# A change to a kernel

A Trainium2 kernel in raw Bass. Each change is traced through the code before it is run; then its result is given, and at the end why.

## The inputs

From the reference program:

~~~python
kernel_name = 'mk_seq_preln_d2_jaxref_r8_4417a1'
~~~

The reference program's inputs, by name, type and shape:

~~~text
L0_attn_x: float32 [2, 1024, 128]
L0_attn_ln1_g: float32 [2, 128]
L0_attn_ln1_b: float32 [2, 128]
L0_attn_ln2_g: float32 [2, 128]
L0_attn_ln2_b: float32 [2, 128]
L0_attn_wq: float32 [2, 128, 128]
L0_attn_bq: float32 [2, 128]
L0_attn_wk: float32 [2, 128, 128]
L0_attn_bk: float32 [2, 128]
L0_attn_wv: float32 [2, 128, 128]
L0_attn_bv: float32 [2, 128]
L0_attn_wo: float32 [2, 128, 128]
L0_attn_w1: float32 [2, 128, 512]
L0_attn_b1: float32 [2, 512]
L0_attn_w2: float32 [2, 512, 128]
L0_ffn_wqkv: float32 [2, 128, 1536]
L0_ffn_q_scale: float32 [2, 64]
L0_ffn_k_scale: float32 [2, 64]
L0_ffn_wo: float32 [2, 512, 128]
L0_ffn_ln_g: float32 [2, 128]
L0_ffn_ln_b: float32 [2, 128]
L0_ffn_w1: float32 [2, 128, 682]
L0_ffn_b1: float32 [2, 682]
L0_ffn_w2: float32 [2, 341, 128]
L0_ffn_b2: float32 [2, 128]
L1_attn_qkv_w: float32 [128, 384]
L1_attn_qkv_b: float32 [384]
L1_attn_rq_w: float32 [128, 32]
L1_attn_rq_b: float32 [32]
L1_attn_rkv_w: float32 [128, 64]
L1_attn_rkv_b: float32 [64]
L1_attn_rout_w: float32 [32, 128]
L1_attn_rout_b: float32 [128]
L1_attn_out_w: float32 [128, 128]
L1_attn_out_b: float32 [128]
L1_attn_gl_w: float32 [8, 1]
L1_attn_gr_w: float32 [8, 1]
L1_ffn_Wr: float32 [128, 64]
L1_ffn_br: float32 [64]
L1_ffn_Wup: float32 [64, 128, 32]
L1_ffn_bup: float32 [64, 32]
L1_ffn_Wgate: float32 [64, 128, 32]
L1_ffn_bgate: float32 [64, 32]
L1_ffn_Wdown: float32 [64, 32, 128]
L1_ffn_bdown: float32 [64, 128]
~~~

## The kernel

This version passes the check below. Parts that the changes do not touch are left out, as marked.

~~~python
from contextlib import ExitStack
import numpy as np
import concourse.bass as bass
from concourse import mybir
P = 128
T = 2048
SEQ = 1024
NB = T // SEQ
NT = T // P
TPS = SEQ // P
CH = 512
NCH = T // CH
# ... lines 13 to 32 left out
def build(nc, a, out):
    ctx = ExitStack()
    with ctx, nc.allow_non_contiguous_dma(reason="biases as columns, one element per partition"):
# ... lines 36 to 56 left out
        psb = ctx.enter_context(nc.psum_tensor("psb", [P, 8, CH], F32))
# ... lines 58 to 65 left out
        bank = [psb[:, i, :] for i in range(8)]
# ... lines 67 to 69 left out
        with ExitStack() as st:
            xtok = sb("xtok", [P, NT, P], stack=st)
# ... lines 72 to 97 left out
        def layer_norm(tag, src, dst, gain=None, bias=None, loads=None, shift=False, add=None):
# ... lines 99 to 102 left out
            with ExitStack() as st:
                xc = sb(f"{tag}_xc", [P, T], stack=st)
                sq = sb(f"{tag}_sq", [P, T], stack=st)
                rstd = sb(f"{tag}_rstd", [P, NT], stack=st)
# ... lines 107 to 110 left out
                with nc.Block() as block:
# ... lines 112 to 140 left out
                    def _(act):
# ... lines 142 to 149 left out
                        act.activation(rstd[:], psb[:, 4, 0:NT], ACT.Sqrt, bias=eps[:, 0:1]).then_inc(std_rdy, 1)
# ... lines 151 to 155 left out
                    def _(pe):
                        for c in range(NCH):
                            if per == 2:
                                pe.wait_ge(moved, 2 * NCH)
                            elif per:
# ... lines 161 to 189 left out
        def attention(tag, kind, units, heads, width, scale, Q, K, V, q_heads, mask, result, bias):
            g = (ready, copied, staged, scored, maxed, shifted, exped, turned, kept, mixed, summed, inverted, normed,
                 back, stored, valued, out_kept, out_turned) = sems(
                "attention", "ready copied staged scored maxed shifted exped turned kept mixed summed inverted normed back "
                             "stored valued out_kept out_turned")
            per = heads // units
            sets = 1 if kind == "full" else per
            keys = {"full": SEQ, "band": 192, "heads": 256}[kind]
# ... lines 198 to 200 left out
            turns = heads * width // P
            with ExitStack() as st:
                qz = sb(f"{tag}_qz", [P, units, per, P], F32 if kind == "band" else F32R, stack=st)
                qt = sb(f"{tag}_qt", [P, units, P], stack=st) if kind == "heads" else None
# ... lines 205 to 209 left out
                su = sb(f"{tag}_su", [P, heads], stack=st)
                osb = sb(f"{tag}_o", [P, heads * width], stack=st)
                vz = sb(f"{tag}_vz", [P, units, 2, per * (VW + width)], stack=st) if kind == "heads" else None
                ot = sb(f"{tag}_ot", [P, units * VW], stack=st) if kind == "heads" else None
                O = psb[:, 6, 0:heads * W]
# ... lines 215 to 226 left out
                def steps(n, first, last, ahead, *rest):
                    U = n * units
                    for k in range(units):
                        if k + 2 < units:
                            ahead(n, k + 2, U + k + 2, False)
                        elif not last:
# ... lines 233 to 235 left out
                def run(eng, begin, ahead, *rest):
# ... lines 237 to 240 left out
                    with eng.Fori(1, NT - 1) as n:
                        steps(n, False, False, ahead, *rest)
                    steps(NT - 1, False, True, ahead, *rest)
                with nc.Block() as block:
                    @block.gpsimd
                    def _(pool):
                        if kind == "band":
                            pool.memset(qz[:], 0.0).then_inc(ready, 1)
                        else:
                            pool.memset((qt[:] if kind == "heads" else su[:]), 0.0).then_inc(ready, 1)
# ... lines 251 to 254 left out
                        if kind == "heads":
# ... lines 256 to 260 left out
                        def tile(n, first):
                            if kind == "heads":
                                pool.wait_ge(copied, n + 1)
                            for k in range(units):
# ... lines 265 to 268 left out
                                elif kind == "band":
# ... lines 270 to 277 left out
                                if kind == "heads":
# ... lines 279 to 283 left out
                        with pool.Fori(1, NT) as n:
                            tile(n, False)
                    per_stage = 2 if kind == "band" else 1
                    @block.tensor
                    def _(pe):
                        def scores(n, k, U, early):
                            b = k % 2
                            pe.wait_ge(staged, (U + 1) * per_stage)
                            if not early:
                                pe.wait_ge(exped if kind == "full" else shifted, U - 1)
                            if kind == "full":
                                for c in range(2):
                                    for i in range(2):
                                        last = pe.matmul(psb[:, 2 * b + c, :], qz[:, k, 0, :],
                                                         K[i][:, k, ds((n // TPS) * SEQ + c * CH, CH)], start=(i == 0), stop=(i == 1))
                            else:
                                for c in range(2):
                                    mw = 2 * keys
                                    pe.matmul(psb[:, 2 * b + c, 0:mw], identb[:], mask[:, ds(((n % TPS + TPS - 1) // TPS) * mw, mw)],
                                              start=True, stop=False, skip_group_check=True)
                                    for h in range(2):
                                        kk = K[:, 2 * k + c, ds(n * P + 64, keys)] if kind == "band" else K[:, k, ds(n * P, keys)]
                                        last = pe.matmul(psb[:, 2 * b + c, h * keys:(h + 1) * keys], qz[:, k, 2 * c + h, :], kk,
                                                         start=False, stop=True, skip_group_check=True)
                            last.then_inc(scored, 1)
                        def turn(n, k, U, first):
                            pe.wait_ge(exped, U + 1)
                            if not (first and k == 0):
                                pe.wait_ge(kept, U)
                            for j in range(8):
                                last = pe.transpose(psb[:, 4 + j // 4, (j % 4) * P:(j % 4 + 1) * P],
                                                    pr[:, k % 2, j * P:(j + 1) * P], ident[:])
                            last.then_inc(turned, 1)
                        def mix(n, k, U):
                            b = k % 2
                            pe.wait_ge(kept, U + 1)
                            o = O[:, k * per * W:(k + 1) * per * W]
                            if kind == "full":
                                for j in range(TPS):
                                    last = pe.matmul(o, pt[:, b, j * P:(j + 1) * P],
                                                     V[:, ds(((n // TPS) * TPS + j) * heads * W + k * W, W)],
                                                     start=(j == 0), stop=(j == TPS - 1))
                            elif kind == "heads":
                                pe.wait_ge(valued, U + 1)
                                for h in range(per):
                                    for j in range(2):
                                        last = pe.matmul(psb[k % 2 * VW:(k % 2 + 1) * VW, 6, k // 2 * P:(k // 2 + 1) * P], vz[:, k, j, h * VW:(h + 1) * VW],
                                                         pt[:, b, (2 * h + j) * P:(2 * h + j + 1) * P],
                                                         start=(h == j == 0), stop=(h == per - 1 and j == 1))
                            else:
                                for h in range(per):
                                    for j in range(2):
                                        last = pe.matmul(o[:, h * W:(h + 1) * W], pt[:, b, (2 * h + j) * P:(2 * h + j + 1) * P],
                                                         V[:, ds((n + j) * heads * W + (k * per + h) * W, W)],
                                                         start=(j == 0), stop=(j == 1))
                            last.then_inc(mixed, 1)
                        def turn_back(n):
                            pe.wait_ge(normed, n + 1)
                            for j in range(turns):
                                last = pe.transpose(psb[:, 7, j * P:(j + 1) * P], osb[:, j * P:(j + 1) * P], ident[:])
                            last.then_inc(back, 1)
                        def turn_out(n):
                            pe.wait_ge(out_kept, n + 1)
                            for j in range(units * VW // P):
                                last = pe.transpose(psb[:, 7, P + j * P:2 * P + j * P], ot[:, j * P:(j + 1) * P], ident[:])
                            last.then_inc(out_turned, 1)
                        def behind(n, k, U, first):
                            if k == 0:
                                if not first:
                                    mix(n - 1, units - 1, U - 1)
                                return
                            if k == 1 and not first:
                                pe.wait_ge(out_kept if kind == "heads" else normed, n)
                            mix(n, k - 1, U - 1)
                            if kind == "heads":
                                if k == 1 and not first:
                                    turn_out(n - 1)
                                if k == 2 and not first:
                                    turn_back(n - 1)
                            elif k == 1 and not first:
                                turn_back(n - 1)
                        run(pe, lambda: pe.wait_ge(ready, 1), scores, turn, behind)
# ... lines 366 to 371 stand in the diff
                        def shift(n, k, U, early):
                            b = k % 2
                            dve.wait_ge(scored, U + 1)
                            if kind == "full":
                                dve.tensor_reduce(mx[:, b, :], sview(b), AX, ALU.max).then_inc(maxed, 1)
                                dve.wait_ge(maxed, U + 1)
                                if not early:
                                    dve.wait_ge(exped, U - 1)
                                dve.tensor_scalar(nm[:, b, :], mx[:, b, :], -scale, None, ALU.mult).then_inc(shifted, 1)
                                return
                            m = mx[:, b, :] if kind == "heads" else mx[:, b, :].rearrange("p (a h) -> p a h", h=2)
                            dve.tensor_reduce(m, sview(b), AX, ALU.max).then_inc(maxed, 1)
                            dve.wait_ge(maxed, U + 1)
                            if not early:
                                dve.wait_ge(exped, U - 1)
                            if kind == "band":
                                dve.tensor_tensor(sh[:, b, :, :].rearrange("p (a h) n -> p a h n", h=2), sview(b),
                                                  m.unsqueeze(3).broadcast_to([P, 2, 2, keys]), ALU.subtract).then_inc(shifted, 1)
                            else:
                                dve.tensor_tensor(sh[:, b, :, :], sview(b), m.unsqueeze(2).broadcast_to([P, sets, keys]),
                                                  ALU.subtract).then_inc(shifted, 1)
                        def total(n, k, U, first):
                            if kind == "band":
                                if k == 0 and not first:
                                    dve.wait_ge(normed, n)
                                dve.wait_ge(exped, U + 1)
                                dve.tensor_reduce(su[:, k * per:(k + 1) * per], pview(k % 2), AX, ALU.add).then_inc(summed, 1)
                        def norm(n):
                            if kind == "heads":
                                dve.wait_ge(out_turned, n + 1)
                                v = psb[:, 7, P:P + units * VW].rearrange("p (k a n) -> p k a n", k=units, a=2)
                                o = v[:, :, 0, :].rearrange("p k (h w) -> p k h w", w=width)
                                sums = v[:, :, 1, :].rearrange("p k (h w) -> p k h w", w=width)[:, :, :, 0]
                                dve.reciprocal(su[:, :].rearrange("p (k h) -> p k h", h=per), sums).then_inc(inverted, 1)
                                dve.wait_ge(inverted, n + 1)
                                dve.tensor_tensor(osb[:, :].rearrange("p (k h w) -> p k h w", h=per, w=width), o,
                                                  su[:, :].rearrange("p (k h) -> p k h", h=per).unsqueeze(3).broadcast_to([P, units, per, width]),
                                                  ALU.mult).then_inc(normed, 1)
                                return
                            dve.wait_ge(mixed, (n + 1) * units)
                            o = O.rearrange("p (h w) -> p h w", w=W)
                            if not ones:
                                dve.wait_ge(summed, (n + 1) * units)
                            dve.reciprocal(su[:], o[:, :, width] if ones else su[:]).then_inc(inverted, 1)
                            dve.wait_ge(inverted, n + 1)
                            dve.tensor_tensor(osb[:, :].rearrange("p (h w) -> p h w", w=width), o[:, :, 0:width],
                                              su[:].unsqueeze(2).broadcast_to([P, heads, width]), ALU.mult).then_inc(normed, 1)
                        def behind(n, k, U, first):
                            if k == (1 if kind == "heads" else 0) and not first:
                                norm(n - 1)
                            total(n, k, U, first)
                        run(dve, lambda: None, shift, behind)
                        norm(NT - 1)
                    @block.scalar
                    def _(act):
                        def keep(n, k, U, first):
                            if kind == "heads":
                                if k == 1 and not first:
# ... lines 430 to 437 stand in the diff
                            act.activation(pt[:, k % 2, :], psb[:, 4:6, :].rearrange("p a n -> p (a n)"), ACT.Copy).then_inc(kept, 1)
                        def exp(n, k, U, early):
                            b = k % 2
                            act.wait_ge(shifted, U + 1)
                            if not early:
                                act.wait_ge(turned, U - 1)
                                if kind == "band":
                                    act.wait_ge(summed, U - 1)
                            if kind == "full":
                                act.activation(pview(b), sview(b), ACT.Exp, bias=nm[:, b, :], scale=scale).then_inc(exped, 1)
                            else:
                                act.activation(pview(b), sh[:, b, :, :], ACT.Exp, scale=scale).then_inc(exped, 1)
                        def keep_out(n):
                            act.wait_ge(mixed, (n + 1) * units)
                            act.activation(ot[:], psb[:, 6, 0:units * VW], ACT.Copy).then_inc(out_kept, 1)
                        def store(n):
                            act.wait_ge(back, n + 1)
                            if turns > 1:
                                act.activation(result[:, :, ds(n * P, P)], bank[7].rearrange("p (j n) -> p j n", n=P), ACT.Copy).then_inc(stored, 1)
                            else:
                                act.activation(result[:, ds(n * P, P)], psb[:, 7, 0:P], ACT.Identity, bias=bias).then_inc(stored, 1)
                        def begin():
                            if kind == "band":
                                act.wait_ge(ready, 2)
                            elif kind == "heads":
                                act.wait_ge(ready, 1)
                        def fetch(n):
                            act.activation(qt[:], Q[:, :, ds(n * P, P)], ACT.Copy).then_inc(copied, 1)
                        def tile(n, first, last):
                            U = n * units
                            for k in range(units):
                                if kind == "heads" and k == 0 and not last:
                                    act.wait_ge(staged, (n + 1) * units)
                                    fetch(n + 1)
                                keep(n, k, U + k, first)
                                if k + 2 < units:
# ... lines 474 to 479 stand in the diff
                        exp(0, 0, 0, True)
                        exp(0, 1, 1, True)
                        tile(0, True, False)
                        with act.Fori(1, NT - 1) as n:
                            tile(n, False, False)
                        tile(NT - 1, False, True)
                        if kind == "heads":
                            keep_out(NT - 1)
                        store(NT - 1)
                clear(g)
        HEADS, DH = 2, 64
        W1 = DH + 1
        layer_norm("n0", X, H)
        with ExitStack() as st:
            wv, wo = (sb(f"A_{n}", [P, P], stack=st) for n in ("wv", "wo"))
            wq, wk = (sb(f"A_{n}", [P, HEADS, 2, DH], stack=st) for n in ("wq", "wk"))
            w1 = sb("A_w1", [P, 4 * P], stack=st)
            w2 = sb("A_w2", [P, 4, P], stack=st)
            g1, b1n, g2, b2n, bv = (sb(f"A_c{n}", [P, 1], stack=st) for n in range(5))
            bq, bk = (sb(f"A_{n}", [P, HEADS], stack=st) for n in ("bq", "bk"))
            bh = sb("A_bh", [P, 4], stack=st)
            bhs = sb("A_bhs", [P, 4], stack=st)
            rot = sb("A_rot", [P, SEQ], stack=st)
            with nc.Fori(0, LAYERS) as l:
                def row(name, l=l):
                    return a[name][ds(l, 1), :]
                def loads(sp, sem, l=l):
                    parts = [(rot[:], a["c_rot"])]
                    for t, b, n in ((wq, bq, "q"), (wk, bk, "k")):
                        for i in range(2):
                            parts.append((t[:, :, i, :], a[f"L0_attn_w{n}"][ds(l, 1)].rearrange("a p (h d) -> (a p) h d", d=DH)))
                            parts.append((b[i * DH:(i + 1) * DH, :], row(f"L0_attn_b{n}").rearrange("a (h d) -> d (a h)", d=DH)))
                    for t, n in ((wv, "wv"), (wo, "wo"), (w1, "w1")):
                        parts.append((t[:], a[f"L0_attn_{n}"][ds(l, 1)].rearrange("a p n -> (a p) n")))
                    parts.append((w2[:], a["L0_attn_w2"][ds(l, 1)].rearrange("a (j p) n -> p (a j) n", p=P)))
                    for t, n in ((g1, "ln1_g"), (b1n, "ln1_b"), (g2, "ln2_g"), (b2n, "ln2_b"), (bv, "bv")):
                        parts.append((t[:], row(f"L0_attn_{n}").rearrange("a p -> p a")))
                    parts.append((bh[:], row("L0_attn_b1").rearrange("a (j p) -> p (a j)", p=P)))
                    for d, s in parts:
                        sp.dma_start(d, s).then_inc(sem, 16)
                    return 16 * len(parts)
                layer_norm("n1", H, XL, g1[:, 0:1], b1n[:, 0:1], loads)
                with ExitStack() as sa:
                    QS = sb("A_Q", [P, HEADS, T], F32R, stack=sa)
                    KH = sb("A_KH", [P, HEADS, T], F32R, stack=sa)
                    KL = sb("A_KL", [P, HEADS, T], F32R, stack=sa)
                    V = sb("A_V", [P, NT * HEADS * W1], stack=sa)
                    att = sb("A_att", [P, T], stack=sa)
                    V3 = V[:, :].rearrange("p (g w) -> p g w", w=W1)
                    g = q_rdy, k_rdy, q_out, k_out, q_upper, k_upper, q_rest, k_rest, v_rdy, v_out = sems(
                        "A1", "q_rdy k_rdy q_out k_out q_upper k_upper q_rest k_rest v_rdy v_out", st)
                    with ExitStack() as sc, nc.Block() as block:
                        qf = sb("A_qf", [P, 2, CH], stack=sc)
                        kf = sb("A_kf", [P, 2, CH], stack=sc)
                        @block.tensor
                        def _(pe):
                            for c in range(NCH):
                                for h in range(HEADS):
                                    n = 2 * c + h
                                    if c:
                                        pe.wait_ge(q_out, n - 1)
                                    pe.matmul(bank[h], wq[:, h, :, :].rearrange("p i d -> p (i d)"), XL[:, cs(c)], start=True, stop=True).then_inc(q_rdy, 1)
                                    if c:
                                        pe.wait_ge(k_out, n - 1)
                                    pe.matmul(bank[2 + h], wk[:, h, :, :].rearrange("p i d -> p (i d)"), XL[:, cs(c)], start=True, stop=True).then_inc(k_rdy, 1)
                                for j in range(4):
                                    last = pe.matmul(psb[:, 4 + c, j * P:(j + 1) * P], XL[:, (4 * c + j) * P:(4 * c + j + 1) * P],
                                                     wv[:], start=True, stop=True)
                                last.then_inc(v_rdy, 1)
                        @block.vector
                        def _(dve):
                            dve.memset(V3[:, :, DH:W1], 1.0)
                            def rest(n):
                                c, h = divmod(n, 2)
                                dve.wait_ge(q_upper, n + 1)
                                dve.tensor_tensor(QS[DH:P, h, cs(c)], qf[DH:P, h, :], QS[DH:P, h, cs(c)], ALU.subtract).then_inc(q_rest, 1)
                            for c in range(NCH):
                                o = (c * CH) % SEQ
                                for h in range(HEADS):
                                    n = 2 * c + h
# ... lines 560 to 639 left out
        with ExitStack() as st:
# ... lines 641 to 675 left out
            with nc.Fori(0, LAYERS) as l:
                with ExitStack() as sa:
                    QT = sb("F_Q", [P, 4, T], stack=sa)
                    KT = sb("F_K", [P, 4, P + T], stack=sa)
                    V = sb("F_V", [P, (NT + 1) * HD], stack=sa)
# ... lines 681 to 684 left out
                    with ExitStack() as sc, nc.Block() as block:
# ... lines 686 to 693 left out
                        HT = NT // 2
# ... lines 695 to 716 left out
                        def _(pe):
# ... lines 718 to 744 left out
                            for o in range(2):
                                turn(NT - 2 + o, o, False)
# ... lines 747 to 784 left out
                        def _(act):
# ... lines 786 to 817 left out
                            for o in range(2):
                                tile(NT - 2 + o, o, False, True)
                                keep(NT - 4 + o)
                            keep(NT - 2)
                            keep(NT - 1)
# ... lines 823 to 881 left out
        with ExitStack() as st:
# ... lines 883 to 915 left out
            with ExitStack() as sa:
# ... lines 917 to 919 left out
                V = sb("G_V", [P, (NT + 1) * P], stack=sa)
# ... lines 921 to 1022 left out
                attention("G2", "heads", 4, HEADS, DH, DH ** -0.5, QX, KX, V, quads[:, :], mask, LT, bqkv[:, 2:3])
            g = (loaded, dstep, pooled, proj, keyed, valued, scored, shifted, exped, turned, kept, mixed, normed, back) = sems(
                "G3", "loaded dstep pooled proj keyed valued scored shifted exped turned kept mixed normed back", st)
            with ExitStack() as sa, nc.Block() as block:
# ... lines 1027 to 1082 left out
                def _(pe):
# ... lines 1084 to 1091 left out
                    for b in range(NB):
# ... lines 1093 to 1102 left out
                        for i in range(4):
                            if i >= 2:
                                pe.wait_ge(kept, 4 * b + i - 1)
                            elif b:
# ... lines 1107 to 1174 left out
        with ExitStack() as st:
# ... lines 1176 to 1231 left out
            with ExitStack() as sa, nc.Block() as block:
                ST = sb("M_ST", [E, T], stack=sa)
                FAB = sb("M_FAB", [P, 2, T], stack=sa)
                lg = FAB[:, 1, 0:NT * E].rearrange("p (t e) -> p t e", e=E)
# ... lines 1236 to 1240 left out
                m1 = sb("M_m1", [P, NT], stack=sa)
# ... lines 1242 to 1244 left out
                Gc = sb("M_Gc", [P, NT], stack=sa)
# ... lines 1246 to 1264 left out
                def _(pe):
# ... lines 1266 to 1278 left out
                    for t in range(NT):
# ... lines 1280 to 1284 left out
                    for t in range(NT):
# ... lines 1286 to 1294 left out
                    for m in range(NT):
# ... lines 1296 to 1301 left out
                        last = pe.matmul(psb[0:E, m // 4, (m % 4) * P:(m % 4 + 1) * P], onesb[:], tied_b[:, m % 2, :],
                                         start=False, stop=(m == NT - 1), skip_group_check=True)
# ... lines 1304 to 1353 left out
                def _(dve):
# ... lines 1355 to 1358 left out
                    step(dve.tensor_tensor(lg, psb[:, 0:2, :].rearrange("p a (t e) -> p (a t) e", e=E),
                                           br[:, :].unsqueeze(1).broadcast_to([P, NT, E]), ALU.add))
                    step(dve.tensor_reduce(m1[:], lg, AX, ALU.max))
                    step(dve.tensor_tensor(lg, lg, m1[:].unsqueeze(2).broadcast_to([P, NT, E]), ALU.subtract))
# ... lines 1363 to 1365 left out
                    dve.tensor_tensor(lg, lg, m1[:].unsqueeze(2).broadcast_to([P, NT, E]), ALU.mult).then_inc(scored, 1)
# ... lines 1367 to 1406 left out
                    for m in range(NT):
# ... lines 1408 to 1418 left out
                    dve.wait_ge(counted, NT)
# ... lines 1420 to 1453 left out
            with ExitStack() as sa, nc.Block() as block:
# ... lines 1455 to 1463 left out
                def _(pe):
# ... lines 1465 to 1469 left out
                    def pair(i, first):
                        for o in range(2):
                            for c in range(NCH):
# ... lines 1473 to 1480 left out
                                elif not (first and o == 0):
# ... lines 1482 to 1517 left out
        g = turned, kept, stored = sems("end", "turned kept stored")
        with ExitStack() as st, nc.Block() as block:
            xtok = sb("ytok", [P, NT, P], stack=st)
# ... lines 1521 to 1533 left out
            def _(sp):
                o = out.rearrange("b (n p) d -> p (b n) d", p=P)
                for c in range(NCH):
                    sp.wait_ge(kept, c + 1)
                    sp.dma_start(o[:, 4 * c:4 * c + 4, :], xtok[:, 4 * c:4 * c + 4, :]).then_inc(stored, 16)
                sp.wait_ge(stored, 16 * NCH)
# ... lines 1540 to 1545 left out
    first, second = np.tile(np.cos(rad), (1, 2)), np.tile(np.sin(rad), (1, 2))
# ... lines 1547 to 1610 left out
~~~

## The check

Each version is built for the chip and then run in the instruction-level simulator with its race detector on. The run must end, and the outputs must be finite and agree with the reference within bounds. A version can fail by a data race, a semaphore race, a deadlock, NaN or inf, wrong values, a read of memory that it has not written, or a refusal by the build. The simulator fills memory that was never written with NaN and refuses most reads of bytes that still belong to an earlier tile. The race detector takes semaphore waits and drains, with what follows from them, as order. Queue order serves between TensorE's matmuls and transposes, except in the row-tile case below; on another engine it does not order a compute instruction's write after an earlier compute instruction's read, whatever the distance. It also counts as data races, when nothing orders them, two engines on one PSUM bank and 32-partition quadrant, reads included; two matmuls from different row tiles of one tiling mode into one bank and quadrant; and two Pool instructions in which different Q7 cores both read or both write the same 16 partitions, the cores being counted from each operand's start partition. A wait on an engine's compute instruction covers its earlier compute instructions. Most reads of SBUF or PSUM bytes last written under another tensor's name are refused, padding included.

## Change 1, to the kernel above

~~~diff
--- before.py
+++ after.py
@@ -366,6 +366,8 @@
                         mix(NT - 1, units - 1, NT * units - 1)
                         if kind == "heads":
                             turn_out(NT - 1)
+                        else:
+                            pe.wait_ge(stored, NT - 1)
                         turn_back(NT - 1)
                     @block.vector
                     def _(dve):
@@ -430,8 +432,6 @@
                                     keep_out(n - 1)
                                 if k == 3 and not first:
                                     store(n - 1)
-                            elif k == 1 and not first:
-                                store(n - 1)
                             act.wait_ge(turned, U + 1)
                             if not (first and k < 2):
                                 act.wait_ge(mixed, U - 1)
@@ -474,6 +474,8 @@
                                     exp(n, k + 2, U + k + 2, False)
                                 elif not last:
                                     exp(n + 1, k + 2 - units, U + k + 2, False)
+                                if kind != "heads" and k == 1 and not first:
+                                    store(n - 1)
                         begin()
                         if kind == "heads":
                             fetch(0)
~~~

### Trace

1. The hunks.
- PE tail: for kinds other than "heads", `pe.wait_ge(stored, NT - 1)` is added before the last `turn_back(NT - 1)`. It touches semaphore `stored` and PSUM bank 7.
- ACT `keep`: the `elif k == 1 and not first: store(n - 1)` branch goes. It waited on `back`, read bank 7, wrote `result` and incremented `stored`.
- ACT `tile`: the same `store(n - 1)` returns at k == 1, after `keep(n, 1, ...)` and the following `exp`.

2. Unit counts. "full" has `sets = 1` and one qz slot per unit, with `HEADS = 2` in layer A, so units is 2. "band" indexes `K[:, 2 * k + c, ...]` in a 4-wide KT, so units is 2. With U = 2n, ACT's tile n becomes: keep(2n), exp(2n+2), keep(2n+1), exp(2n+3), store(n-1).

3. Can `turn_back(n-1)` overwrite bank 7 while store(n-2) reads it? Store(n-2) now closes ACT tile n-1. The old cover, `kept` reaching 2n from keep(2n-1), precedes store(n-2), so it no longer serves. On PE in tile n at k = 1, however, `turn` runs first with `pe.wait_ge(kept, U)` at U = 2n+1. That increment is keep(n, 0), queued on ACT after store(n-2). `mix(n, 0)` waits for the same value with `pe.wait_ge(kept, U + 1)`, U = 2n. A wait on an engine's compute instruction covers its earlier compute instructions. For n = 2, turn_back(1) follows kept >= 5, which is keep U = 4 in tile 2, after store(0) at the end of tile 1. For n = 15, kept >= 31 is keep U = 30, after store(13). The loop trips are ordered.

4. The tail. `mix(NT-1, 1, 31)` waits kept >= 32, which is keep U = 31; store(14) now comes after it on ACT. Without more, turn_back(15) would collide with store(14) on bank 7, which the Trainium skill's PSUM page calls a collision by bank and quadrant. The added wait asks for stored >= 15. Stores 0 to 14 make exactly 15 increments, all on ACT, the last being store(14). The new wait closes this.

5. Can the new wait hang? Store(14) waits back >= 15, given by turn_back(14) in PE tile 15 at k = 1, before the tail. Its ACT predecessor keep U = 31 needs turned >= 32 and mixed >= 30, both issued by PE earlier. In tile 15 `last` is true, so no exp stands between. Store(15) needs back >= 16, after the wait. No cycle.

6. Does delaying the store behind exp(2n+3) make a cycle in the loop? That exp needs shifted >= 2n+4, hence scored 2n+4 from PE's scores in tile n, k = 1, which need exped >= 2n+2 ("full") or shifted >= 2n+2 ("band"). It also needs turned >= 2n+2, from turn(n, 1), which needs exped 2n+2 (ACT tile n-1) and kept 2n+1. For "band", summed >= 2n+2 comes from DVE's total in tile n, k = 1, which needs exped 2n+2. DVE's norm(n-1) needs mixed 2n, from PE tile n, k = 0. None of them waits on `stored` or on store(n-1). Back >= n follows from kept 2n+1, which is already issued. The printed waits close it; Pool's staging lines are left out, though PE's own progress needs nothing new from ACT.

7. Did keep or exp lean on the removed early wait on `back`? keep(2n+1) writes pt slot 1, last read by mix(2n-1): `act.wait_ge(mixed, U - 1)` with U = 2n+1 asks 2n, which is that mix. Banks 4 and 5 are covered by `turned` >= 2n+2. exp(2n+3) overwrites pr slot 1, read by turn(2n+1), covered by `turned` >= 2n+2; for "band" DVE's read is covered by `summed` >= 2n+2. None needed the store.

8. osb: norm(n-1) overwrites what turn_back(n-2) read. Its wait, mixed >= 2n, is mix(n-1, 1), later on PE than turn_back(n-2) in tile n-1. This does not pass through the store.

9. Is every store made, once and in order? Tile 0 skips through `first`, tiles 1 to 15 store 0 to 14, and the final `store(NT - 1)` does 15. Operands and destination are unchanged. A later write to `result` moves no read ahead of its data.

10. Semaphore `stored`: one incrementing engine, one wait, and it is in `g`, cleared by `clear(g)` after the block. No other increment can meet the wait, since store 15 depends on PE passing it. "heads" keeps its branch and its tail.

11. Forecast: a pass. The riskiest new access is store(14)'s read of bank 7 against turn_back(15), closed by `pe.wait_ge(stored, NT - 1)`; in the loop, `pe.wait_ge(kept, U)` in `turn` does the same.

Verdict before the run: it passes the check (chance of passing: 94 in 100).

### Result

The version passed the check.

## Why change 1 passed

A near version failed with a data race:

~~~text
PsumBankConflict: PSUM bank conflict (core 0): PE WRITE(psb) and the earlier Activation READ(psb) both use PSUM bank 7, partitions 0-31, and nothing orders them: the earlier instruction is Activation instruction #113 and engine PE is only synchronized with Activation instructions through #112.
Prior Instruction I-1095 : ACT Activation wait:S[attention_back]>=15 out=[dt.float32@A_att_set+1792:[[2048, 128], [1, 128]]] in=[dt.float32@psb_set+3584:[[4096, 128], [1, 128]], dt.float32@A_c4_set:[[1, 128], [1, 1]], 1, 0] func=ActivationFunctionType.Identity  update:S[attention_stored]++1
[cut]
~~~

From that version to this one:

~~~diff
--- before.py
+++ after.py
@@ -367,4 +367,6 @@
                         if kind == "heads":
                             turn_out(NT - 1)
+                        else:
+                            pe.wait_ge(stored, NT - 1)
                         turn_back(NT - 1)
                     @block.vector
~~~

The place most likely to break was PE's last `turn_back(NT - 1)`, which writes PSUM bank 7 while ACT may still be reading it in `store(NT - 2)`. The store now stands behind `keep(n, k, U + k, first)`. In the last tile the `kept` increment to 32, which `mix(NT - 1, units - 1, NT * units - 1)` awaits, therefore precedes store(14). Before the change that store came first, so the same wait covered it.

The near version lacks `pe.wait_ge(stored, NT - 1)`. Its message names I-1095, the bank 7 read with `attention_back]>=15` and output offset 1792 = 14 × 128, which is store(14). It is Activation #113, and PE is synchronized only through #112, likely keep U = 31. The added wait asks for 15, and stores 0 to 14 make 15 increments.

In the loop, `pe.wait_ge(kept, U)` in `turn` at k = 1 needs keep(n, 0), queued after store(n-2), so the earlier turn_backs are ordered.

The rule is in the message and the stated check: two engines on one bank and quadrant must be ordered, reads included. The PSUM page says such an overlap raises `PSUM_COLLISION`. Neither version has run on a chip.

The trace in hindsight. The forecast was right. Step 4 decided it: with "store(14) now comes after it on ACT", the tail loses its cover, and the added wait restores it; the near version's message shows this pair. The recount of step 3 holds: for n = 15, kept >= 31 is keep U = 30, after store(13). 

Step 2's two units in layer A and step 6's Pool staging rest on left-out lines. So does step 10's "one wait" on `stored`: no other is printed, but part of the attention code and the body of `clear` are not shown. The pass settles for the simulator the doubts about a cycle, about the loop's bank 7 reuse and about the clearing of `stored`.

To carry over. When a PSUM read moves after the instruction whose semaphore covered it, recheck each later write to that bank, the tail after the loop included, and count the increments any replacement wait needs.
